# A change to a kernel

A Trainium2 kernel in raw Bass. Each change is traced through the code before it is run; then its result is given, and at the end why.

## The inputs

The reference program's inputs, by name, type and shape:

~~~text
L0_attn_x: float32 [8, 512, 256]
L0_attn_qw: float32 [256, 256]
L0_attn_qb: float32 [256]
L0_attn_kw: float32 [256, 256]
L0_attn_vw: float32 [256, 256]
L0_attn_vb: float32 [256]
L0_attn_ow: float32 [256, 256]
L0_attn_ob: float32 [256]
L0_attn_lna_w: float32 [256]
L0_attn_lnb_w: float32 [256]
L0_attn_lnc_w: float32 [16]
L0_attn_lnd_w: float32 [16]
L0_attn_lqw: float32 [16, 16]
L0_attn_lqb: float32 [16]
L0_attn_lkw: float32 [16, 16]
L0_attn_lkb: float32 [16]
L0_attn_lvw: float32 [16, 16]
L0_attn_lvb: float32 [16]
L0_ffn_router_weight: float32 [32, 256]
L0_ffn_router_bias: float32 [32]
L0_ffn_gate_w: float32 [32, 128, 256]
L0_ffn_up_w: float32 [32, 128, 256]
L0_ffn_down_w: float32 [32, 256, 128]
L0_ffn_shared_gate_w: float32 [256, 256]
L0_ffn_shared_up_w: float32 [256, 256]
L0_ffn_shared_down_w: float32 [256, 256]
~~~

## The kernel

This version passes the check below. Parts that the changes do not touch are left out, as marked.

~~~python
import itertools
from contextlib import ExitStack
import numpy as np
import concourse.bass as bass
from concourse import mybir
F32 = mybir.dt.float32
BF16 = mybir.dt.bfloat16
I32 = mybir.dt.int32
U16 = mybir.dt.uint16
U32 = mybir.dt.uint32
ALU = mybir.AluOpType
ACT = mybir.ActivationFunctionType
AX = mybir.AxisListType
P = 128
BATCH, CTX, D = 8, 512, 256
HEADS, HD = 16, 16
ROWS = 16
TOKENS = BATCH * CTX
TT = TOKENS // P
REST = (CTX - ROWS) // ROWS
E, I, TOPK = 32, 128, 4
GROUPS, GSIZE, TOPG = 4, 8, 2
PAIRS = TOKENS * TOPK
KC = D // P
# ... lines 25 to 29 left out
CAP = TOKENS + P
SPARE = E * CAP
CAP_TILES = CAP // P
USED_MOST = (PAIRS + E * (P - 1)) // P
GROUPS_OF_TILES = [(1, 5), (5, 9), (9, 17), (17, 25), (25, 32)]
PARTS = [(1, 9), (9, 17), (17, 32)]
# ... lines 36 to 42 stand in the diff
PART = 11
LATER = [(a, a + PART) for a in range(FIXED, USED_MOST, PART)]
assert LATER[-1][1] == USED_MOST
# ... lines 46 to 54 stand in the diff
SHARED = TT // 2
UNITS = []
for _q in range(SHARED // 2):
    _a, _b = 2 * _q, 2 * _q + 1
    _last = [("down", _a - 2), ("down", _a - 1)] if _q else []
    if _q < SHARED // 2 - 1:
        UNITS += [("gate", _a), *_last, ("up", _a), ("gate", _b), ("up", _b)]
# ... lines 62 to 92 stand in the diff
ROW_AT = {}
for _name, _n in ROW_PARTS:
# ... lines 95 to 103 left out
def build_program(nc, x, qkvo, gate_up, down, sh_gate_up, sh_down, router, rows, cols, local, out,
                  tokens_dram, pairs_dram):
    ctx = ExitStack()
    with ctx:
        def sb(name, shape, dt=F32):
            return ctx.enter_context(nc.sbuf_tensor(name, shape, dt))
        def sem(name):
            return ctx.enter_context(nc.semaphore(name))
        two_banks = [ctx.enter_context(nc.psum_tensor(f"two_banks{i}", [P, 2, 512], F32)) for i in range(4)]
        bank = [two_banks[i // 2][:, i % 2, :] for i in range(8)]
        gu_w = sb("gu_w", [P, E, KC, 2 * I])
# ... lines 115 to 118 left out
        slots_dram = nc.dram_tensor("slots_dram", (SPARE + P, ROW), F32).ap()
        gu_flat = gu_w[:, :].rearrange("p e c i -> p (e c i)")
# ... lines 121 to 125 left out
        def by_expert(first, k):
            at = first + sum(spans[:k])
            return routed[:, at:at + spans[k]].rearrange("p (e t) -> p e t", e=E)
# ... lines 129 to 135 stand in the diff
        ident = sb("ident", [P, P])
# ... lines 137 to 143 left out
        wts = sb("wts", [P, TT, TOPK])
        slot_i = sb("slot_i", [P, TT * TOPK], I32)
# ... lines 146 to 152 stand in the diff
        def row(name):
# ... lines 154 to 157 left out
        work = routing[:, 4 * TT * E:].rearrange("p (m n) -> p m n", m=3)
        def piece(k, n=1):
# ... lines 160 to 164 left out
        def att(k, n=1):
            return scratch[:, 2 * TT * E + TT * E // 2 + k * D:2 * TT * E + TT * E // 2 + (k + n) * D]
        work_flat = work[:, :, :].rearrange("p m n -> p (m n)")
        def att_w(k, n=1):
# ... lines 169 to 176 stand in the diff
        iota_g = sb("iota_g", [P, GROUPS])
        iota_u = sb("iota_u", [P, 2])
        ecol = sb("ecol", [P, 8])
        loopb = sb("loopb", [P, 26 * D])
        def lb(k, n=1):
            return loopb[:, k * D:(k + n) * D]
        xg = lb(0, 17)[:, 0:RING * (D + 4)].rearrange("p (r d) -> p r d", d=D + 4)
        more = work[:, 1:3, :].rearrange("p a n -> p (a n)")
        yb = [more[:, k * D:(k + 1) * D] for k in range(OUTS)]
        silu = att(0).rearrange("p (r n) -> p r n", r=2)
        hid = att(1).rearrange("p (r n) -> p r n", r=2)
        hidT = att(2).rearrange("p (r n) -> p r n", r=2)
# ... lines 189 to 195 stand in the diff
        att_mem_b = dn_w[:, 16:18, :].rearrange("p e d -> p (e d)")
# ... lines 197 to 203 left out
        ones_f = lb(23, 3)[:, 4 * P:5 * P]
        at_a, at_b, at_c = att(0), att(1), att(2)
# ... lines 206 to 211 stand in the diff
        q_cur = att_w(11).rearrange("p (c t) -> p c t", c=KC)
# ... lines 213 to 224 left out
        gu_in = [sem(f"gu_in{h}") for h in range(2)]
        dn_in = [sem(f"dn_in{h}") for h in range(2)]
        shared_w_in = sem("shared_w_in")
        blank_made = sem("blank_made")
        blanked = sem("blanked")
# ... lines 230 to 234 left out
        xn_turned = sem("xn_turned")
# ... lines 236 to 246 left out
        blanks_known = sem("blanks_known")
        spare_made = sem("spare_made")
        slots_ready = sem("slots_ready")
        staged = sem("staged")
        moved = [sem(f"moved{r}") for r in range(RING)]
        ecol_ready = sem("ecol_ready")
        table_turned = sem("table_turned")
        tables_ready = sem("tables_ready")
# ... lines 255 to 266 left out
        up_done = sem("up_done")
# ... lines 268 to 271 left out
        pair_added = sem("pair_added")
# ... lines 273 to 280 left out
        early_turn_ps = [bank[0][:, 0:D].rearrange("p (c t) -> p c t", c=KC),
                         bank[7][:, 0:D].rearrange("p (c t) -> p c t", c=KC)]
# ... lines 283 to 289 stand in the diff
        logit_0_ps = bank[7][:, D:D + E]
# ... lines 291 to 298 left out
        def _(sp):
            sp.dma_start(x_sb[:, 0, :], x[:, 0:ROWS, :]).then_inc(att_x_in, 16)
            sp.dma_start(row_sb[:, 0:FIRST_ROWS], rows[:, 0:FIRST_ROWS].to_broadcast([P, FIRST_ROWS])).then_inc(ob_in, 16)
            for g, (a, b) in enumerate(GROUPS_OF_TILES):
                sp.dma_start(x_sb[:, a:b, :].rearrange("p j d -> p (j d)"),
                             x_rest[:, :, (a - 1) * D:(b - 1) * D]).then_inc(x_in[g], 16)
                if g == 0:
                    sp.dma_start(rt_w[:, :, :], router).then_inc(router_in, 16)
            sp.dma_start(row_sb[:, FIRST_ROWS:], rows[:, FIRST_ROWS:].to_broadcast([P, ROW_LEN - FIRST_ROWS])
                         ).then_inc(small_in, 16)
            sp.dma_start(sgu_w[:, :, :, :], sh_gate_up).then_inc(shared_w_in, 16)
            sp.dma_start(sdn_w[:, :, :], sh_down).then_inc(shared_w_in, 16)
# ... lines 311 to 356 stand in the diff
                rows_at.clear()
# ... lines 358 to 361 left out
            sp.wait_ge(parts_scattered, 1)
            def store(a, b):
                if a == 0:
                    sp.dma_start(out[:, 0:ROWS, :], x_sb[:, 0, :]).then_inc(stored, 16)
# ... lines 366 to 368 left out
            for n in range(TT):
                if n >= LOADS:
                    sp.wait_ge(tile_summed, n - LOADS + 1)
# ... lines 372 to 382 left out
        def _(pool):
            made = [0]
            def const(ins):
                made[0] += 1
                ins.then_inc(consts_made, 1)
                pool.wait_ge(consts_made, made[0])
            const(pool.memset(half[:, :], -0.5))
            const(pool.memset(ident[:, :], 0.0))
            const(pool.affine_select(ident[:, :], ident[:, :], [[-1, P]], ALU.not_equal, 1.0, base=0,
                                     channel_multiplier=1))
# ... lines 393 to 400 left out
            for mask, n, width in ((head_mask, HEADS // 2, HD), (quad_mask, 4, 32)):
                const(pool.memset(mask[:, :], 1.0))
                const(pool.affine_select(mask[:, :], mask[:, :], [[-width, n]], ALU.is_ge, 0.0, base=0,
# ... lines 404 to 412 stand in the diff
                q = batch_mask[32 * g:32 * g + 32]
                const(pool.affine_select(q[:, 0, :], q[:, 0, :], [[0, ROWS]], ALU.is_ge, MASKED, base=ROWS - 1,
                                         channel_multiplier=-1))
                const(pool.affine_select(q[:, 1, :], q[:, 1, :], [[0, ROWS]], ALU.is_ge, MASKED, base=-ROWS,
                                         channel_multiplier=1))
# ... lines 418 to 424 left out
            const(pool.iota(pair_ids[:, :], [[1, TT * TOPK]], base=0, channel_multiplier=TT * TOPK))
            const(pool.affine_select(lower[:, :], ones_b[:, :], [[1, P]], ALU.is_gt, 0.0, base=0,
# ... lines 427 to 432 stand in the diff
            assert made[0] == N_CONSTS
            for what in ROOTS[3:]:
                inverse_root(what)
# ... lines 436 to 442 stand in the diff
                pool.wait_ge(staged, 2 * n + 2)
                for k in range(TOPK):
                    r = n % MOVES * TOPK + k
                    at = t * TOPK + k
                    pool.indirect_dma_start(out=slots_dram,
                                            out_offset=bass.IndirectOffsetOnAxis(ap=slot_i[:, at:at + 1], axis=0),
                                            in_=xg[:, r, 0:ROW], in_offset=None).then_inc(moved[r], 16)
                    pool.memset(pause[:, n * TOPK + k:n * TOPK + k + 1], 0.0)
            def scatter(u):
                pool.wait_ge(y_ready, u + 1)
                pool.indirect_dma_start(out=pairs_dram,
                                        out_offset=bass.IndirectOffsetOnAxis(
                                            ap=xg[:, u % RING, D:ROW].bitcast(I32), axis=0),
                                        in_=yb[u % OUTS], in_offset=None, bounds_check=PAIRS - 1,
# ... lines 457 to 463 stand in the diff
                    scatter(u)
# ... lines 465 to 469 left out
        def _(act):
            act.dma_start(col_sb[:, :], cols).then_inc(attw_in, 16)
            act.dma_start(local_sb[:, :, :], local).then_inc(attw_in, 16)
            def normalise(n, t):
                if n >= 4:
                    act.wait_ge(xn_turned, n - 3)
# ... lines 476 to 498 left out
            def units(a, b):
                for unit, j in UNITS[a:b]:
                    if unit == "gate":
                        act.wait_ge(gate_done, j + 1)
                        wait_if(act, pair_hid_ready, j)
                        act.activation(pair_silu, gate_ps, ACT.Silu).then_inc(pair_silu_done, 1)
                    elif unit == "down":
                        act.wait_ge(pair_y_done, j + 1)
                        act.activation(pair_kept_in[j], pair_y_ps.rearrange("p i d -> p (i d)"), ACT.Copy
                                       ).then_inc(pair_kept, 1)
# ... lines 509 to 527 left out
            for step in range(ATT_STEPS):
# ... lines 529 to 544 left out
                if step + 1 in LOGIT_STEPS:
                    act.wait_ge(att_pe, step + 1)
                    act.activation(at_T[:, :, :].rearrange("p c t -> p (c t)"), att_ps[1][:, 0:D], ACT.Copy
                                   ).then_inc(att_ready, 1)
                if step - 1 in LOGIT_STEPS:
                    act.wait_ge(att_pe, step + 1)
# ... lines 551 to 556 left out
            units(BEFORE_TURN, BEFORE_LOGITS)
            load_table(ACT.Sigmoid)
# ... lines 559 to 572 stand in the diff
            def gate(u):
                act.wait_ge(gu_done, u + 1)
                wait_if(act, hid_ready, u - 1)
                act.activation(silu[:, u % 2, 0:I], bank[2 + u % 2][:, 0:I], ACT.Silu).then_inc(silu_done, 1)
# ... lines 577 to 584 stand in the diff
                keep_x(a + 1)
# ... lines 586 to 590 left out
                        keep_y(u - 2)
# ... lines 592 to 598 stand in the diff
        def _(pe):
            pe.wait_ge(consts_made, 3)
            def turn(n):
# ... lines 602 to 607 left out
                ins.then_inc(xn_turned, 1)
            def logits(n, o):
                pe.wait_ge(xnT_ready, n + 1)
                for c in range(KC):
                    ins = pe.matmul(o, xnT[:, n, c, :], rt_w[:, c, :], start=(c == 0), stop=(c == KC - 1),
                                    skip_group_check=True)
                ins.then_inc(logits_done, 1)
            def logits_of_tile(n):
                part, at = [(k, n + 1 - a) for k, (a, b) in enumerate(PARTS) if a <= n + 1 < b][0]
                logits(n, logit_ps[part][:, at * E:(at + 1) * E])
            def rank(part):
                pe.wait_ge(hot_ready, part + 1)
                if part < len(PARTS):
                    a, b = PARTS[part]
                    pe.matmul(rank_ps[part], ones_b[:, :], prefix[part][:, :, 0:b - a].rearrange("p e t -> p t e"), start=True,
# ... lines 623 to 631 stand in the diff
                ins.then_inc(rank_done, 1)
            for n in range(TT - 1):
# ... lines 634 to 638 left out
                if n == RANK_EARLY:
                    pe.wait_ge(consts_made, N_CONSTS)
# ... lines 641 to 647 left out
            def units(a, b):
                for unit, j in UNITS[a:b]:
                    if unit == "gate":
                        if j == 0:
                            pe.wait_ge(shared_w_in, 32)
                        wait_if(pe, pair_silu_done, j)
                        if j == SHARED - 2:
                            pe.wait_ge(xnT_ready, TT)
                        gate_or_up(j, sgu_w[:, :, :, 0:I], gate_ps).then_inc(gate_done, 1)
                    elif unit == "up":
                        wait_if(pe, pair_hid_ready, j)
                        gate_or_up(j, sgu_w[:, :, :, I:2 * I], up_ps).then_inc(up_done, 1)
                    else:
                        q, h = divmod(j, 2)
                        pe.wait_ge(pair_hid_ready, 2 * q + 2)
                        if j == 0:
                            pe.wait_ge(scores_done, len(PARTS))
                        wait_if(pe, pair_kept, j)
                        for i in range(2):
                            for m in range(2):
                                t = (2 * h + i) * P
# ... lines 669 to 674 stand in the diff
                step[0] += 1
# ... lines 676 to 681 stand in the diff
            for m, src in enumerate((at_a, at_b)):
# ... lines 683 to 757 left out
            logits(TT - 1, logit_0_ps)
# ... lines 759 to 769 stand in the diff
                for c in range(KC):
                    ins = pe.transpose(turn_ps[u % 2][:, c, :], xg[:, u % RING, c * P:(c + 1) * P], ident[:, :])
                ins.then_inc(x_turned, 1)
            def gate_up_of(u, eid):
# ... lines 774 to 780 stand in the diff
                wait_if(pe, hid_ready, u - 1)
# ... lines 782 to 785 left out
            def turn_hid(u):
                pe.wait_ge(hid_ready, u + 1)
                wait_if(pe, hidT_ready, u - 1)
                pe.transpose(bank[4 + u % 2][:, 0:P], hid[:, u % 2, 0:I], ident[:, :]).then_inc(hid_turned, 1)
            def down_of(u, eid):
                pe.wait_ge(hidT_ready, u + 1)
                if u == 0:
                    pe.wait_ge(dn_in[0], 16)
                    pe.wait_ge(dn_in[1], 16)
                    pe.wait_ge(pair_kept, SHARED)
# ... lines 796 to 800 left out
            def part(a, end):
                ids = {}
                def load_ids(u):
# ... lines 804 to 810 stand in the diff
                load_ids(a)
                turn_x(a)
                load_ids(a + 1)
# ... lines 814 to 823 stand in the diff
                turn_hid(end - 1)
# ... lines 825 to 830 left out
        def _(dve):
            done = [0]
            def seq(ins):
                done[0] += 1
                ins.then_inc(dve_seq, 1)
                dve.wait_ge(dve_seq, done[0])
# ... lines 837 to 873 left out
            def chosen(a, b, nth, work):
# ... lines 875 to 919 left out
                masked = work[:, 0, 0:n * E].rearrange("p (t e) -> p t e", e=E)
# ... lines 921 to 926 stand in the diff
                    k = nth - 1
# ... lines 928 to 934 left out
            def slots_of(a, b, nth, counts, start, chosen_of):
                n = b - a
                placed_ab = placed3[:, a:b]
                dve.wait_ge(rank_done, nth)
# ... lines 939 to 944 left out
                seq(ins)
# ... lines 946 to 964 stand in the diff
            def units(a, b):
                for unit, j in UNITS[a:b]:
                    if unit == "up":
                        q, m = divmod(j, 2)
                        dve.wait_ge(pair_silu_done, j + 1)
                        dve.wait_ge(up_done, j + 1)
                        wait_if(dve, pair_y_done, 2 * q)
                        dve.tensor_tensor(pair_hid[:, m, :], pair_silu, up_ps, ALU.mult).then_inc(pair_hid_ready, 1)
            def add_pairs(where, at):
                for j in ADD_AT.get((where, at), []):
                    dve.wait_ge(pair_kept, j + 1)
                    dve.wait_ge(staged, 2 * (2 * j + 2))
                    if j < SHARED - 1:
                        x_of = x_sb[:, 2 * j + 1:2 * j + 3, :].rearrange("p t d -> p (t d)")
                        dve.tensor_tensor(x_of, x_of, pair_kept_in[j], ALU.add).then_inc(pair_added, 1)
                    else:
                        dve.tensor_tensor(x_sb[:, TT - 1, :], x_sb[:, TT - 1, :], pair_kept_in[j][:, 0:D], ALU.add)
                        seq(dve.tensor_tensor(x_sb[:, 0, :], x_sb[:, 0, :], pair_kept_in[j][:, D:], ALU.add))
                        dve.sem_inc(pair_added, 1)
            def from_pe():
                pes[0] += 1
                for step in range(ahead[0], pes[0]):
                    units(*UNITS_FROM[step:step + 2])
# ... lines 988 to 995 stand in the diff
                pes[0] += 1
# ... lines 997 to 1014 left out
            dve.wait_ge(consts_made, N_CONSTS)
# ... lines 1016 to 1022 stand in the diff
                next_of(0)
# ... lines 1024 to 1027 left out
            dve.scalar_tensor_tensor(shift[:, a:b], mv[:, a:b, 0:1].rearrange("p t a -> p (t a)"), -1.0,
                                     rstd[:, a:b], ALU.mult, ALU.mult).then_inc(norm_ready, 1)
# ... lines 1030 to 1138 left out
            seq(dve.tensor_scalar(var_e[:, 0:1], mv[:, 0, 1:2], EPS, None, ALU.add))
            newton(rstd[:, 0:1], var_e[:, 0:1], hst[:, 6, 0:1])
# ... lines 1141 to 1179 stand in the diff
                a, b = HALVES[h]
                k, op = divmod(part, 3)
                if k < TOPK and op == 0:
                    seq(dve.tensor_tensor(tmp3[:, a:b], placed3[:, a:b], top8[:, a:b, k:k + 1].to_broadcast([P, b - a, E]),
                                          ALU.is_equal))
                elif k < TOPK and op == 1:
                    seq(dve.tensor_tensor(tmp3[:, a:b], tmp3[:, a:b], sc3[:, a:b], ALU.mult))
                elif k < TOPK:
                    seq(dve.tensor_reduce(wts[:, a:b, k:k + 1], tmp3[:, a:b], AX.X, ALU.add))
                elif op == 0:
                    seq(dve.tensor_reduce(sum4[:, a:b], wts[:, a:b, :], AX.X, ALU.add))
                    seq(dve.tensor_scalar(sum4[:, a:b], sum4[:, a:b], 1e-20, None, ALU.add))
                else:
                    seq(dve.reciprocal(sum4[:, a:b], sum4[:, a:b]))
                    seq(dve.tensor_scalar(sum4[:, a:b], sum4[:, a:b], ROUTE_SCALE, None, ALU.mult))
                    seq(dve.tensor_tensor(wts[:, a:b, :], wts[:, a:b, :],
                                          sum4[:, a:b].unsqueeze(2).to_broadcast([P, b - a, TOPK]), ALU.mult))
# ... lines 1197 to 1201 left out
            def keep_hid(u):
                dve.wait_ge(hid_turned, u + 1)
                wait_if(dve, y_done, u - 1)
# ... lines 1205 to 1215 stand in the diff
            used_parts(dve, slots, part)
            for n in range(0, TT, 2):
                for k in range(TOPK):
                    for i, m in enumerate((n, n + 1)):
                        if k == 0:
                            dve.wait_ge(pairs_in[m % LOADS], 16 * (m // LOADS + 1))
                        else:
                            dve.wait_ge(added, n * (TOPK - 1) + 2 * (k - 1) + i + 1)
# ... lines 1224 to 1229 left out
def kernel(**inputs):
# ... lines 1231 to 1236 left out
    gate_up = np.concatenate([a["gate_w"], a["up_w"]], axis=1).transpose(0, 2, 1)
# ... lines 1238 to 1262 left out
~~~

## The check

Each version is built for the chip and then run in the instruction-level simulator with its race detector on. The run must end, and the outputs must be finite and agree with the reference within bounds. A version can fail by a data race, a semaphore race, a deadlock, NaN or inf, wrong values, a read of memory that it has not written, or a refusal by the build. The simulator fills memory that was never written with NaN and refuses most reads of bytes that still belong to an earlier tile.

## Change 1, to the kernel above

~~~diff
--- before.py
+++ after.py
@@ -36,7 +36,7 @@
 HALVES = [(0, 16), (16, 32)]
 OUT_GROUPS = [(0, 1), (1, 9), (9, 17), (17, 25), (25, 28), (28, 30), (30, 32)]
 LOADS = 8
-N_CONSTS = 30
+N_CONSTS = 31
 MAGIC = float(0x5f3759df)
 HUGE = 3e38
 FIXED = 137
@@ -46,9 +46,11 @@
 MOVES = 4
 RING = MOVES * TOPK
 ROW = D + 1
-BLANK_ROWS = 2 * P
+EARLY = 32
+assert EARLY <= (PARTS[1][1] - 1) * TOPK - E * (P - 1) // P
 OUTS = 8
 EIDS = 4
+TABLE = 160
 ATT_STEPS = 4 + 6 * ITERATIONS - 1 + 2
 LOGIT_STEPS = [4 + 6 * it + 2 for it in range(ITERATIONS)]
 ROOTS = [1, GROUPS_OF_TILES[0], 1, *GROUPS_OF_TILES[1:4]]
@@ -62,31 +64,36 @@
     else:
         UNITS += [*_last, ("gate", _a), ("up", _a), ("gate", _b), ("up", _b), ("down", _a), ("down", _b)]
 UNITS_AT = [2, 2, 2, 2]
-UNITS_AT += [2, 2, 2, 3, 1, 1]
-UNITS_AT += [2, 1, 2, 2, 1, 1]
-UNITS_AT += [1, 1, 2, 2, 1, 2, 1]
+UNITS_AT += [2, 2, 2, 3, 2, 2]
+UNITS_AT += [1, 2, 2, 2, 1, 1]
+UNITS_AT += [1, 1, 2, 2, 0, 1, 1]
 assert len(UNITS_AT) == ATT_STEPS
 UNITS_FROM = [sum(UNITS_AT[:_i]) for _i in range(ATT_STEPS + 1)]
 UNITS_AT_OF = [max(i for i in range(ATT_STEPS) if UNITS_FROM[i] <= UNITS.index(("down", j))) for j in range(SHARED)]
 BEFORE_TURN = UNITS_FROM[-1] + 2
 BEFORE_LOGITS = BEFORE_TURN + 2
 assert BEFORE_LOGITS == UNITS.index(("gate", SHARED - 2))
-ROUTE_AT = {0: [(1, 0), (1, 1)], 1: [(1, 2), (1, 3)], 2: [(1, 4)], 3: [(1, 5), (1, 6)],
-            4: [(2, 0)], 5: [(2, 1)], 6: [(2, 2)], 7: [(2, 3)], 8: [(2, 4)], 9: [(2, 5), (2, 6)]}
-RANK_AT = {step + 1: part for step, pieces in ROUTE_AT.items() for part, piece in pieces if piece == 4}
+ROUTE_AT = {0: [(1, 0), (1, 1)], 1: [(1, 2), (1, 3)], 2: [(1, 4), (1, 5)], 3: [(1, 6), (1, 7)],
+            4: [(2, 0)], 5: [(2, 1)], 6: [(2, 2)], 7: [(2, 3)], 8: [(2, 4)], 9: [(2, 5)], 10: [(2, 6)], 11: [(2, 7)]}
+RANK_AT = {step + 1: part for step, pieces in ROUTE_AT.items() for part, piece in pieces if piece == 5}
+TABLE_AT = 12
+TABLE_STEP = 5
 EARLY_STAGE = {14: 0, 18: 1, 22: 2, 26: 3}
 RANK_EARLY = 18
-SCATTER_US, FIRST_US, ATT_US, STEP_US = 5.2, 47.0, 62.0, 5.5
+SCATTER_US, FIRST_US, LANDING_US = 5.1, 46.5, 5.0
+STEP_US = [60, 64, 73, 81, 88, 95, 99, 104, 110, 117, 122, 126, 129, 133, 139, 143, 146, 149, 154, 161, 165, 169, 172]
+assert len(STEP_US) == ATT_STEPS
+def att_step(us, least=0):
+    steps = [i for i in range(least, ATT_STEPS) if STEP_US[i] >= us]
+    return ("att", steps[0]) if steps else ("tail", 0)
 STAGE_AT = {}
 for _n in range(MOVES, TT - 1):
-    _us = FIRST_US + SCATTER_US * _n - 9.6
-    _at = max(int((_us - ATT_US) / STEP_US), 0)
-    STAGE_AT.setdefault(("att", _at) if _at < ATT_STEPS else ("tail", 0), []).append(_n)
+    STAGE_AT.setdefault(att_step(FIRST_US + SCATTER_US * (_n - MOVES + 1) + LANDING_US), []).append(_n)
+KEPT_IN_XNT = 12
 ADD_AT = {}
 for _j in range(SHARED):
-    _at = max(int((FIRST_US + SCATTER_US * (2 * _j + 1) - 7.0 - ATT_US) / STEP_US), 2 + UNITS_AT_OF[_j])
-    ADD_AT.setdefault(("att", _at) if _at < ATT_STEPS else ("tail", 0), []).append(_j)
-KEPT_IN_XNT = 12
+    _at = att_step(FIRST_US + SCATTER_US * (2 * _j + 2 - MOVES) + LANDING_US + 3.0, 2 + UNITS_AT_OF[_j])
+    ADD_AT.setdefault(("tail", 1) if _j >= KEPT_IN_XNT else _at, []).append(_j)
 ROW_PARTS = [("ob", D), ("bias", E), ("lna", D), ("lnb", D), ("lqb", HD), ("lkb", HD), ("lvb", HD), ("lnc", HD),
              ("lnd", HD)]
 FIRST_ROWS = D + E
@@ -129,7 +136,7 @@
         hot = [by_expert(0, k) for k in range(len(PARTS))]
         prefix = [by_expert(sum(spans), k) for k in range(len(PARTS))]
         resets = [by_expert(2 * sum(spans), 0), by_expert(2 * sum(spans), 0), by_expert(2 * sum(spans) - spans[1], 2)]
-        blank = gu_flat[:, 24 * D:24 * D + 2 * ROW].rearrange("p (j d) -> p j d", d=ROW)
+        blank = sb("blank", [P, ROW])
         row_sb = sb("row_sb", [P, ROW_LEN])
         col_sb = sb("col_sb", [P, 4])
         rt_w = sb("rt_w", [P, KC, E])
@@ -146,7 +153,8 @@
         pause = sb("pause", [P, TT * TOPK], BF16)
         pair_ids = sb("pair_ids", [P, TT * TOPK], I32)
         used = sb("used", [1, 4], I32)
-        tables = sb("tables", [1, 4 * P], I32)
+        tables = sb("tables", [1, 2, TABLE], I32)
+        chunk = sb("chunk", [P, 3, E + 1])
         blank_at = sb("blank_at", [1, E], I32)
         first_slot = sb("first_slot", [P, E])
         next_slot = sb("next_slot", [P, E])
@@ -169,8 +177,8 @@
             return work_flat[:, k * D:(k + n) * D]
         load4 = gu_w[:, 0:2 * LOADS].rearrange("p (s e) c i -> p s (e c i)", s=LOADS
                                                ).rearrange("p s (k d) -> p s k d", k=TOPK)
-        small = sb("small", [P, 7, TT * GROUPS])
-        e_row = sb("e_row", [P, 8, E])
+        small = sb("small", [P, 7, TT * GROUPS // 2])
+        e_row = sb("e_row", [P, 9, E])
         top8 = sb("top8", [P, TT, 8])
         lower = sb("lower", [P, P], BF16)
         ones_b = sb("ones_b", [P, P], BF16)
@@ -189,7 +197,7 @@
         xT = att(3, 2).rearrange("p (r c t) -> p r c t", r=2, c=KC)
         pair_silu = lb(17, 2)
         pair_kept_in = [xnT[:, 2 * j:2 * j + 2].rearrange("p n c t -> p (n c t)") for j in range(KEPT_IN_XNT)] + [
-            att_w(5, 2), att_w(9, 2), att(3, 2), lb(23, 2)]
+            att_w(0, 2), att_w(2, 2), lb(23, 2), lb(17, 2)]
         pair_hid = lb(19, 4).rearrange("p (m t) -> p m t", m=2)
         table_out = sb("table_out", [P, 16])
         att_mem = dn_w[:, 0:16, :].rearrange("p e d -> p (e d)")
@@ -206,6 +214,7 @@
         at_d = sb("at_d", [P, D])[:, :]
         inT = att(3, 2).rearrange("p (m c t) -> p m c t", m=2, c=KC)
         at_T = att(5).rearrange("p (c t) -> p c t", c=KC)
+        late_work = att(5)[:, 0:3 * E].rearrange("p (m n) -> p m n", m=3)
         prob = att_w(0, 2)
         probT = att_w(2, 2).rearrange("p (j t) -> p j t", j=4)
         att_out = att_w(8, 3).rearrange("p (i n) -> p i n", i=3)
@@ -283,7 +292,8 @@
         logit_ps = [bank[4], bank[5], bank[6]]
         rank_ps = [bank[1][:, 0:8 * E], bank[1][:, 8 * E:16 * E], bank[1][:, 0:15 * E], bank[1][:, 0:E]]
         total_ps = bank[1][:, 15 * E:16 * E]
-        table_ps = bank[5][0:1, 0:4 * P]
+        early_total_ps = bank[1][:, 0:E]
+        table_ps = bank[1][0:1, :].rearrange("p (k n) -> p k n", k=4)
         att_ps = [bank[4], bank[5], bank[7], bank[0]]
         gate_ps, up_ps = bank[2], bank[3]
         pair_y_ps = bank[6].rearrange("p (i d) -> p i d", i=2)
@@ -311,46 +321,58 @@
             sp.dma_start(w4[:, :, :, :], qkvo).then_inc(w4_in, 16)
             sp.dma_start(dn_w[:, 18:E], down[:, 18:E]).then_inc(dn_in[1], 16)
             sp.wait_ge(blank_made, 2)
-            sp.dma_start(slots_dram[SPARE:SPARE + P, :], blank[:, 0, :]).then_inc(spare_made, 16)
-            sp.wait_ge(blanks_known, 1)
-            for first in range(0, E, 4):
-                _, starts = nc.values_load_multi_w_load_instructions(
-                    blank_at[0:1, first:first + 4], engines=(mybir.EngineType.SP,), min_val=0, max_val=SPARE - BLANK_ROWS,
-                    skip_runtime_bounds_check_because="a slot of an expert that is followed by P or more rows of its own")
-                for at in starts:
-                    sp.dma_start(slots_dram[bass.ds(at, BLANK_ROWS), :].rearrange("(p j) d -> p (j d)", j=2),
-                                 blank[:, :, :].rearrange("p j d -> p (j d)")).then_inc(blanked, 16)
-            sp.wait_ge(blanked, 16 * E)
-            sp.wait_ge(spare_made, 16)
-            sp.wait_ge(xn_turned, TT - 1)
+            sp.dma_start(slots_dram[SPARE:SPARE + P, :], blank[:, :]).then_inc(spare_made, 16)
+            sp.wait_ge(slots_ready, len(PARTS))
             for m in range(2):
                 e = slice(8 * m, 8 * m + 8)
                 sp.dma_start(gu_w[:, e], gate_up[:, e]).then_inc(gu_in[0], 16)
+            sp.wait_ge(up_done, 10)
+            sp.wait_ge(pair_added, 10)
+            sp.dma_start(gu_w[:, 16:26], gate_up[:, 16:26]).then_inc(gu_in[1], 16)
             sp.wait_ge(norm_ready, len(GROUPS_OF_TILES) + 1)
             sp.dma_start(dn_w[:, 0:18], down[:, 0:18]).then_inc(dn_in[0], 16)
+            sp.wait_ge(up_done, SHARED - 2)
+            sp.wait_ge(pair_added, KEPT_IN_XNT)
+            sp.dma_start(gu_w[:, 26:E - 2], gate_up[:, 26:E - 2]).then_inc(gu_in[1], 16)
             sp.wait_ge(up_done, SHARED)
-            sp.wait_ge(pair_added, KEPT_IN_XNT)
-            for m in range(2, 4):
-                e = slice(8 * m, 8 * m + 8)
-                sp.dma_start(gu_w[:, e], gate_up[:, e]).then_inc(gu_in[1], 16)
+            sp.dma_start(gu_w[:, E - 2:], gate_up[:, E - 2:]).then_inc(gu_in[1], 16)
+            sp.wait_ge(spare_made, 16)
+            blanks_at = {}
+            def make_blank(e):
+                if e == 0:
+                    sp.wait_ge(blanks_known, 1)
+                first = e // EIDS * EIDS
+                if first not in blanks_at:
+                    _, blanks_at[first] = nc.values_load_multi_w_load_instructions(
+                        blank_at[0:1, first:first + EIDS], engines=(mybir.EngineType.SP,), min_val=0, max_val=SPARE - P,
+                        skip_runtime_bounds_check_because="a slot of an expert that is followed by P or more rows of its own")
+                sp.dma_start(slots_dram[bass.ds(blanks_at[first][e % EIDS], P), :], blank[:, :]).then_inc(blanked, 16)
             rows_at = {}
             def load_row(u):
                 first = u // EIDS * EIDS
                 if first not in rows_at:
                     _, rows_at[first] = nc.values_load_multi_w_load_instructions(
-                        tables[0:1, 2 * P + first:2 * P + first + EIDS], engines=(mybir.EngineType.SP,), min_val=0,
+                        tables[0:1, 1, first:first + EIDS], engines=(mybir.EngineType.SP,), min_val=0,
                         max_val=SPARE, skip_runtime_bounds_check_because="clamped to the spare rows where the table is made")
                 return rows_at[first][u % EIDS]
             def load_tile(u):
-                if u >= RING:
+                if u < RING:
+                    sp.wait_ge(moved[u], 16 * len(range(u, TT * TOPK, RING)))
+                else:
                     sp.wait_ge(x_turned, u - RING + 1)
                     sp.wait_ge(scattered[(u - RING) % OUTS], 16 * ((u - RING) // OUTS + 1))
                 sp.dma_start(xg[:, u % RING, 0:ROW], slots_dram[bass.ds(load_row(u), P), :]).then_inc(xg_in[u % RING], 16)
             sp.wait_ge(tables_ready, 1)
-            for r in range(RING):
-                sp.wait_ge(moved[r], 16 * len(range(r, TT * TOPK, RING)))
+            for n in range((PARTS[1][1] - 1) * TOPK - RING, (PARTS[1][1] - 1) * TOPK):
+                sp.wait_ge(moved[n % RING], 16 * (n // RING + 1))
             for u in range(FIXED):
+                if u == EARLY:
+                    sp.wait_ge(blanked, 16 * E)
+                    sp.wait_ge(tables_ready, 2)
                 load_tile(u)
+                if EARLY // 2 <= u < EARLY:
+                    for e in range(2 * u - EARLY, 2 * u - EARLY + 2):
+                        make_blank(e)
             for k in range(OUTS):
                 sp.wait_ge(scattered[k], 16 * len(range(k, FIXED, OUTS)))
             def part(a, b):
@@ -404,9 +426,8 @@
                                          channel_multiplier=1))
                 const(pool.affine_select(mask[:, :], mask[:, :], [[width, n]], ALU.is_ge, 0.0, base=width - 1,
                                          channel_multiplier=-1))
-            pool.memset(blank[:, :, 0:D], 0.0).then_inc(blank_made, 1)
-            pool.iota(blank[:, :, D:ROW].rearrange("p j a -> p (j a)").bitcast(I32), [[0, 2]], base=PAIRS,
-                      channel_multiplier=0).then_inc(blank_made, 1)
+            pool.memset(blank[:, 0:D], 0.0).then_inc(blank_made, 1)
+            pool.iota(blank[:, D:ROW].bitcast(I32), [[0, 1]], base=PAIRS, channel_multiplier=0).then_inc(blank_made, 1)
             inverse_root(ROOTS[0])
             const(pool.memset(batch_mask[:, :, :], 0.0))
             for g in range(4):
@@ -427,6 +448,7 @@
                                      channel_multiplier=-1))
             inverse_root(ROOTS[2])
             const(pool.memset(e_row[:, :, :], 0.0))
+            const(pool.memset(chunk[:, :, :], 0.0))
             for k in (0, 2):
                 const(pool.memset(resets[k], 1.0))
                 const(pool.memset(resets[k][:, :, 0:1], 0.0))
@@ -436,7 +458,6 @@
             for n in range(TT):
                 t = (n + 1) % TT
                 if t == 0:
-                    pool.wait_ge(blanked, 16 * E)
                     pool.wait_ge(slots_ready, len(PARTS) + 1)
                 else:
                     pool.wait_ge(slots_ready, 1 + [a <= t < b for a, b in PARTS].index(True))
@@ -457,7 +478,7 @@
                                         oob_is_err=False).then_inc(scattered[u % OUTS], 16)
             for u in range(FIXED):
                 scatter(u)
-            pool.wait_ge(tables_ready, 1)
+            pool.wait_ge(tables_ready, 2)
             slots = pool.value_load(used[0:1, 0:1], min_val=0, max_val=USED_MOST)
             def part(a, b):
                 for u in range(a, b):
@@ -559,14 +580,13 @@
             act.wait_ge(logits_done, TT)
             scores(0, 1, logit_0_ps)
             load_table(ACT.Silu)
-            units(BEFORE_LOGITS, len(UNITS))
             for n in STAGE_AT.get(("tail", 0), []):
                 stage(n)
+            units(BEFORE_LOGITS, BEFORE_LOGITS + 4)
             stage(TT - 1)
+            units(BEFORE_LOGITS + 4, len(UNITS))
             def keep_x(u):
                 act.wait_ge(x_turned, u + 1)
-                if u == 0:
-                    act.wait_ge(pair_added, SHARED - 1)
                 if u >= 2:
                     act.wait_ge(gu_done, u - 1)
                 act.activation(xT[:, u % 2], turn_ps[u % 2], ACT.Copy).then_inc(xT_ready, 1)
@@ -577,8 +597,6 @@
             def keep_y(u):
                 act.wait_ge(y_done, u + 1)
                 wait_if(act, scattered[u % OUTS], 16 * (u // OUTS))
-                if u == 0:
-                    act.wait_ge(pair_added, SHARED - 2)
                 act.activation(yb[u % OUTS], y_ps(u), ACT.Copy).then_inc(y_ready, 1)
             def part(a, b):
                 keep_x(a)
@@ -592,7 +610,7 @@
                 for u in range(b - 2, b):
                     keep_y(u)
             part(0, FIXED)
-            act.wait_ge(tables_ready, 1)
+            act.wait_ge(tables_ready, 2)
             slots = act.value_load(used[0:1, 0:1], min_val=0, max_val=USED_MOST)
             used_parts(act, slots, part)
         @block.tensor
@@ -623,9 +641,9 @@
                               stop=False, skip_group_check=True)
                     ins = pe.matmul(rank_ps[part], lower[:, :], hot[part][:, :, 1:].rearrange("p e t -> p t e"), start=False,
                                     stop=True, skip_group_check=True)
-                    if part == len(PARTS) - 1:
-                        ins = pe.matmul(total_ps, ones_b[:, :], prefix[part][:, :, b - a], start=True, stop=True,
-                                        skip_group_check=True)
+                    if part:
+                        ins = pe.matmul(early_total_ps if part == 1 else total_ps, ones_b[:, :], prefix[part][:, :, b - a],
+                                        start=True, stop=True, skip_group_check=True)
                 else:
                     pe.matmul(rank_ps[part], lower[:, :], hot_0[:, :], start=True, stop=True, skip_group_check=True)
                     ins = pe.matmul(total_ps, ones_b[:, :], hot_0[:, :], start=True, stop=True, skip_group_check=True)
@@ -669,6 +687,11 @@
                                 ins = pe.matmul(pair_y_ps[:, i, :], pair_hid[:, m, t:t + P], sdn_w[:, m, :], start=(m == 0),
                                                 stop=(m == 1))
                         ins.then_inc(pair_y_done, 1)
+            def turn_table(nth):
+                pe.wait_ge(ecol_ready, nth)
+                for c in range(2 * nth):
+                    ins = pe.matmul(table_ps[:, c, :], ecol[:, c:c + 1], ident[:, :], start=True, stop=True)
+                ins.then_inc(table_turned, 1)
             step = [0]
             def after_dve():
                 units(*UNITS_FROM[step[0]:step[0] + 2])
@@ -676,6 +699,8 @@
                 pe.wait_ge(att_ready, step[0])
                 if step[0] in RANK_AT:
                     rank(RANK_AT[step[0]])
+                if step[0] == TABLE_AT + 1:
+                    turn_table(1)
             after_dve()
             pe.wait_ge(attw_in, 32)
             pe.wait_ge(scores_done, len(PARTS))
@@ -759,11 +784,8 @@
             units(BEFORE_LOGITS, BEFORE_LOGITS + 4)
             rank(len(PARTS))
             units(BEFORE_LOGITS + 4, len(UNITS))
-            pe.wait_ge(ecol_ready, 1)
-            for c in range(4):
-                ins = pe.matmul(table_ps[:, c * P:(c + 1) * P], ecol[:, c:c + 1], ident[:, :], start=True, stop=True)
-            ins.then_inc(table_turned, 1)
             pe.wait_ge(tables_ready, 1)
+            pe.wait_ge(blanks_known, 1)
             def turn_x(u):
                 pe.wait_ge(xg_in[u % RING], 16 * (u // RING + 1))
                 wait_if(pe, xT_ready, u - 1)
@@ -774,7 +796,7 @@
                 pe.wait_ge(xT_ready, u + 1)
                 if u == 0:
                     pe.wait_ge(gu_in[0], 32)
-                    pe.wait_ge(gu_in[1], 32)
+                    pe.wait_ge(gu_in[1], 48)
                     pe.wait_ge(pair_silu_done, SHARED)
                 elif u == 1:
                     pe.wait_ge(pair_hid_ready, SHARED)
@@ -804,7 +826,7 @@
                     first = u // EIDS * EIDS
                     if first not in ids:
                         _, ids[first] = nc.values_load_multi_w_load_instructions(
-                            tables[0:1, first:first + EIDS], engines=(mybir.EngineType.PE,), min_val=0, max_val=E - 1,
+                            tables[0:1, 0, first:first + EIDS], engines=(mybir.EngineType.PE,), min_val=0, max_val=E - 1,
                             skip_runtime_bounds_check_because="clamped to E - 1 where the table is made")
                 def eid(u):
                     return ids[u // EIDS * EIDS][u % EIDS]
@@ -814,10 +836,14 @@
                 turn_x(a + 1)
                 for u in range(a, end):
                     gate_up_of(u, eid(u))
+                    if u == TABLE_STEP:
+                        turn_table(2)
                     if u > a:
                         turn_hid(u - 1)
                     if u > a + 1:
                         down_of(u - 2, eid(u - 2))
+                    if u == TABLE_STEP:
+                        pe.wait_ge(tables_ready, 2)
                     if u + 2 < end:
                         load_ids(u + 2)
                         turn_x(u + 2)
@@ -921,6 +947,7 @@
                 for t in range(a, b):
                     ins = dve.match_replace(masked[:, t - a, :], top8[:, t, :], sel3[:, t - a, :], -HUGE)
                 seq(ins)
+                yield
                 if a == 0:
                     dve.tensor_scalar(hot_0[:, :], masked[:, 0, :], -HUGE, None, ALU.is_equal).then_inc(hot_ready, 1)
                 else:
@@ -946,19 +973,74 @@
                 dve.tensor_scalar(slot_i[:, a * TOPK:b * TOPK].rearrange("p (t k) -> p t k", k=TOPK), top8[:, a:b, 0:TOPK],
                                   -1.0, None, ALU.add).then_inc(slots_ready, 1)
                 yield
+            passed2 = e_row[:, 5:9, :].rearrange("p k e -> p (k e)")
             placed = sel
             placed3 = placed.rearrange("p (t e) -> p t e", e=E)
             pieces = [itertools.chain(chosen(*PARTS[k], k + 1, early_work), slots_of(*PARTS[k], k + 1, rank_ps[k], first_slot,
                                                                                    hot[k][:, :, 1:].rearrange("p e t -> p t e")))
                       for k in range(len(PARTS))]
-            pieces.append(itertools.chain(chosen(0, 1, len(PARTS) + 1, work),
+            pieces.append(itertools.chain(chosen(0, 1, len(PARTS) + 1, late_work),
                                           slots_of(0, 1, len(PARTS) + 1, rank_ps[-1], next_slot,
                                                    hot_0[:, :].unsqueeze(1))))
             def next_of(part):
                 next(pieces[part])
-            def know_blanks():
+            def know_next():
                 seq(dve.tensor_tensor(next_slot[:, :], total_ps, first_slot[:, :], ALU.add))
-                dve.tensor_scalar(blank_at[0:1, :], next_slot[0:1, :], -1.0, None, ALU.add).then_inc(blanks_known, 1)
+            total, number, counts, ends, step = (e_row[:, k, :] for k in range(5))
+            number = number.bitcast(I32)
+            before, taken = chunk[:, 0, :], chunk[:, 1, :]
+            def passed_by(columns):
+                n = len(columns)
+                passed, steps = (e_row[:, 5, :], e_row[:, 6, :]) if n == 1 else (passed2[:, 0:E * n], passed2[:, E * n:2 * E * n])
+                passed = passed.rearrange("p (c e) -> p c e", e=E)
+                steps = steps.rearrange("p (c e) -> p c e", e=E)
+                for c in columns:
+                    ins = dve.tensor_tensor(passed[:, c, :], ends, iota_u[:, c:c + 1].to_broadcast([P, E]), ALU.is_le)
+                seq(ins)
+                seq(dve.tensor_tensor(steps, passed, step.unsqueeze(1).to_broadcast([P, n, E]), ALU.mult))
+                dve.tensor_reduce(ecol[:, 4:4 + n], passed, AX.X, ALU.add)
+                seq(dve.tensor_reduce(ecol[:, 6:6 + n], steps, AX.X, ALU.add))
+                seq(dve.tensor_scalar(ecol[:, 0:n], ecol[:, 4:4 + n], float(E - 1), None, ALU.min))
+            def early_counts():
+                seq(dve.tensor_copy(number, early_total_ps))
+                seq(dve.tensor_scalar(number, number, 7, None, ALU.logical_shift_right))
+                seq(dve.tensor_copy(counts, number))
+            def early_table():
+                seq(dve.tensor_tensor_scan(ends, chunk[:, 2, 0:E], counts, 0.0, ALU.add, ALU.add))
+                seq(dve.tensor_scalar(step, counts, -1.0, float(CAP_TILES), ALU.mult, ALU.add))
+                seq(dve.tensor_scalar(before[:, 1:], ends, float(EARLY), None, ALU.min))
+                seq(dve.tensor_tensor(taken[:, 0:E], before[:, 1:], before[:, 0:E], ALU.subtract))
+                passed_by([0])
+                seq(dve.tensor_tensor(ecol[:, 1:2], ecol[:, 6:7], iota_u[:, 0:1], ALU.add))
+                dve.tensor_scalar(ecol[:, 1:2], ecol[:, 1:2], float(SPARE // P), None, ALU.min).then_inc(ecol_ready, 1)
+            def keep_early_table():
+                dve.wait_ge(table_turned, 1)
+                dve.tensor_copy(tables[0:1, 0, 0:EARLY], table_ps[:, 0, 0:EARLY])
+                dve.tensor_scalar(tables[0:1, 1, 0:EARLY], table_ps[:, 1, 0:EARLY], float(P), None, ALU.mult
+                                  ).then_inc(tables_ready, 1)
+            def late_table():
+                seq(dve.tensor_tensor(total, total_ps, next_slot[:, :], ALU.add))
+                dve.tensor_scalar(blank_at[0:1, :], total[0:1, :], -1.0, None, ALU.add).then_inc(blanks_known, 1)
+                seq(dve.scalar_tensor_tensor(number, total, float(P - 1), first_slot[:, :], ALU.add, ALU.subtract))
+                seq(dve.tensor_scalar(number, number, 7, None, ALU.logical_shift_right))
+                seq(dve.tensor_copy(counts, number))
+                seq(dve.tensor_tensor_scan(ends, chunk[:, 2, 0:E], counts, 0.0, ALU.add, ALU.add))
+                seq(dve.tensor_copy(used[0:1, 0:1], ends[0:1, E - 1:E]))
+                seq(dve.scalar_tensor_tensor(step, counts, -1.0, taken[:, 1:], ALU.mult, ALU.add))
+                seq(dve.tensor_scalar(step, step, float(CAP_TILES), None, ALU.add))
+                seq(dve.scalar_tensor_tensor(ends, ends, float(EARLY), before[:, 1:], ALU.add, ALU.subtract))
+                passed_by([0, 1])
+                seq(dve.scalar_tensor_tensor(ecol[:, 2:4], ecol[:, 6:8], taken[:, 0:1], iota_u[:, :], ALU.add, ALU.add))
+                dve.tensor_scalar(ecol[:, 2:4], ecol[:, 2:4], -float(EARLY), float(SPARE // P), ALU.add, ALU.min
+                                  ).then_inc(ecol_ready, 1)
+            def keep_late_table():
+                dve.wait_ge(table_turned, 2)
+                late = TABLE - P
+                dve.tensor_copy(tables[0:1, 0, EARLY:P], table_ps[:, 0, EARLY:])
+                dve.tensor_copy(tables[0:1, 0, P:], table_ps[:, 1, 0:late])
+                dve.tensor_scalar(tables[0:1, 1, EARLY:P], table_ps[:, 2, EARLY:], float(P), None, ALU.mult)
+                dve.tensor_scalar(tables[0:1, 1, P:], table_ps[:, 3, 0:late], float(P), None, ALU.mult
+                                  ).then_inc(tables_ready, 1)
             pes, exps, ahead = [0], [0], [0]
             def to_pe(ins):
                 ins.then_inc(att_ready, 1)
@@ -988,8 +1070,14 @@
                     add_pairs("att", step)
                     for part, piece in ROUTE_AT.get(step, []):
                         next_of(part)
-                        if (part, piece) == (2, 5):
-                            know_blanks()
+                        if (part, piece) == (1, 6):
+                            early_counts()
+                        elif (part, piece) == (2, 6):
+                            know_next()
+                    if step == TABLE_AT:
+                        early_table()
+                    elif step == TABLE_AT + 1:
+                        keep_early_table()
                 ahead[0] = pes[0]
                 dve.wait_ge(att_pe, pes[0])
             def by_scalar():
@@ -1016,7 +1104,7 @@
             seq(dve.memset(hot[0][:, :, 0], 0.0))
             next_of(0)
             shifts(*GROUPS_OF_TILES[3])
-            for _ in range(4):
+            for _ in range(5):
                 next_of(0)
             add_bias(4)
             for _ in range(2):
@@ -1141,39 +1229,19 @@
             dve.scalar_tensor_tensor(shift[:, 0:1], mv[:, 0, 0:1], -1.0, rstd[:, 0:1], ALU.mult, ALU.mult
                                      ).then_inc(norm_ready, 1)
             units(UNITS_FROM[-1], BEFORE_LOGITS)
+            add_pairs("tail", 0)
             unit = BEFORE_LOGITS
             for _ in range(4):
                 next_of(3)
                 units(unit, unit + 1)
                 unit += 1
             next_of(3)
+            next_of(3)
             units(unit, len(UNITS))
             next_of(3)
             next_of(3)
-            rest, number, counts, ends = (e_row[:, k, :] for k in range(4))
-            number = number.bitcast(I32)
-            passed, counted = e_row[:, 4:6, :], e_row[:, 6:8, :]
-            seq(dve.tensor_tensor(rest, total_ps, next_slot[:, :], ALU.add))
-            seq(dve.scalar_tensor_tensor(number, rest, float(P - 1), first_slot[:, :], ALU.add, ALU.subtract))
-            seq(dve.tensor_scalar(number, number, 7, None, ALU.logical_shift_right))
-            seq(dve.tensor_copy(counts, number))
-            seq(dve.memset(rest, 0.0))
-            seq(dve.tensor_tensor_scan(ends, rest, counts, 0.0, ALU.add, ALU.add))
-            dve.tensor_copy(used[0:1, 0:1], ends[0:1, E - 1:E])
-            for c in range(2):
-                ins = dve.tensor_tensor(passed[:, c, :], ends, iota_u[:, c:c + 1].to_broadcast([P, E]), ALU.is_le)
-            seq(ins)
-            seq(dve.tensor_tensor(counted, passed, counts.unsqueeze(1).to_broadcast([P, 2, E]), ALU.mult))
-            dve.tensor_reduce(ecol[:, 4:6], passed, AX.X, ALU.add)
-            seq(dve.tensor_reduce(ecol[:, 6:8], counted, AX.X, ALU.add))
-            dve.tensor_scalar(ecol[:, 0:2], ecol[:, 4:6], float(E - 1), None, ALU.min)
-            seq(dve.scalar_tensor_tensor(ecol[:, 2:4], ecol[:, 4:6], float(CAP_TILES), ecol[:, 6:8], ALU.mult, ALU.subtract))
-            seq(dve.tensor_tensor(ecol[:, 2:4], ecol[:, 2:4], iota_u[:, :], ALU.add))
-            dve.tensor_scalar(ecol[:, 2:4], ecol[:, 2:4], float(SPARE // P), None, ALU.min).then_inc(ecol_ready, 1)
-            dve.wait_ge(table_turned, 1)
-            dve.tensor_copy(tables[0:1, 0:2 * P], table_ps[:, 0:2 * P])
-            dve.tensor_scalar(tables[0:1, 2 * P:], table_ps[:, 2 * P:], float(P), None, ALU.mult).then_inc(tables_ready, 1)
-            add_pairs("tail", 0)
+            late_table()
+            add_pairs("tail", 1)
             sum4 = small[:, 6, 0:TT]
             def weights(part):
                 h, part = divmod(part, 3 * TOPK + 2)
@@ -1205,11 +1273,13 @@
                 dve.tensor_copy(hidT[:, u % 2, 0:P], bank[4 + u % 2][:, 0:P]).then_inc(hidT_ready, 1)
             def part(a, end):
                 for u in range(a, end):
+                    if u == TABLE_STEP:
+                        keep_late_table()
                     hidden(u)
                     if u > a:
                         keep_hid(u - 1)
-                    if 4 <= u < 4 + 2 * (3 * TOPK + 2):
-                        weights(u - 4)
+                    if 8 <= u < 8 + 2 * (3 * TOPK + 2):
+                        weights(u - 8)
                 keep_hid(end - 1)
             part(0, FIXED)
             slots = dve.value_load(used[0:1, 0:1], min_val=0, max_val=USED_MOST)
~~~

### Trace

1. Hunks in order.
- Constants: `N_CONSTS` 31, `EARLY` 32, `TABLE` 160, `UNITS_AT`, `ROUTE_AT`, `RANK_AT` on piece 5, `STAGE_AT`, `ADD_AT`.
- Buffers: `blank` becomes its own tensor, `tables` is [1,2,160], `chunk` is new, `small` is halved, `e_row` has 9 rows. `pair_kept_in` 12..15 move and `late_work` is in `att(5)`.
- PSUM: `early_total_ps` and `table_ps` in bank 1.
- SP: `gu_w` loads are split, blanks are written between tile loads, and 32 tiles load early.
- Pool: one more const, and the `blanked` wait goes.
- ACT: tail order changes, and two `pair_added` waits go.
- PE: `turn_table(1)` and `turn_table(2)`. DVE: early and late tables, and `keep_late_table` at u = 5.

2. Constants and space. Pool gains one `const(...)`, for `chunk`, giving 31. Bytes per partition: blank +1028, tables -768, chunk +396, small -1792, e_row +128, so the total falls by 1008. The largest part has 15 tiles, and 15*4 = 60 fits in 64. The uses of `small` inside `chosen` are left out.

3. Are there always 32 full early tiles? Parts 0 and 1 hold 16 tiles, so 64 tiles' worth of pairs. Flooring 32 experts loses less than 32, leaving at least 33. The assert checks 32 <= 64 - 31.

4. Early table values. `ends` is the running sum of floors. For tile u of expert x, the row is u + sum over e<x of (33 - counts[e]), which `ecol[:, 6:7]` plus `iota_u` gives. Correct.

5. Late table values. `step[e]` = 33 - counts[e] + taken[e+1], which looks shifted by one. With `taken[:, 0:1]` added, the sum is taken[0..x], and -32 removes the start. The wanted row is 33x + taken[x] + (u - start[x]), with start[x] = 32 + sum over e<x of (counts - taken). Both agree. `taken[:, 32]` is zero from the memset. `before[:, 0]` is zero too. Past the last expert the row reaches at least the spare tile and is clamped. `USED_MOST` is 159, so the last group 156..159 fits in 160.

6. e_row overlap. Rows 0..4 hold total, number, counts, ends, step. With n = 2, `passed2` puts passed in rows 5-6 and steps in 7-8. With n = 1 rows 5 and 6 are used. No overlap. The name `step` is local in `from_pe`, so its loop does not alter the outer AP.

7. Generator counts. A yield is added before `hot_ready`, so hot moves from piece 4 to 5 and there are 8 pieces. Part 0 gets 1+5+2, parts 1 and 2 get 0..7, part 3 gets 4+1+1+2 = 8.

8. Bank 1. `rank(1)` writes columns 256:512 and the early total 0:32, over `rank_ps[0]`, whose pieces finish before DVE raises `hot_ready` for part 1. `early_counts` runs after piece 6 has waited on `rank_done`. `rank(2)` needs `hot_ready` 3, later in DVE order. `know_next` reads `total_ps` at index 10, and `turn_table(1)` waits for `ecol_ready` from index 12. `rank(3)` waits on `hot_ready` 4, after `keep_early_table`. No open accumulation is cut by a clear, which the Trainium skill's PSUM page says would give silent wrong sums.

9. Could PE step 13 wait on DVE work deferred by `by_scalar`? `LOGIT_STEPS` are 6, 12, 18, and ACT takes `att_pe` 12 and 14. With DVE taking 13, its `from_pe` runs range(11, 13), including index 12, before waiting. Thus `ecol_ready` comes first. Index 13 waits on `table_turned` 1, which PE reaches at step 13. The call list itself is left out, but the ACT lines agree.

10. `turn_table(2)` at u = 5. PE has passed `xT_ready` 6, so the turned tile 5 is consumed. Tile 7 is turned only after `pe.wait_ge(tables_ready, 2)`. DVE waits `table_turned` 2 before `hidden(5)`. PE meanwhile needs `hid_ready` 5 and `hidT_ready` 4, both given by u = 4. No cycle. `turn_ps` is defined in left-out lines; the odd step suits bank 1. Before `turn_x(0)`, PE waits `blanks_known`, raised after the `total_ps` read.

11. SP tile loads. n runs 48..63, each waiting `moved[n % 16]` for 64, four moves per slot, which covers n = 0..15, tiles 1..16. Load u < 16 then waits `moved[u]` for 128, all eight moves. Slots 12..15 include tile 0's move, which needs `slots_ready` 4 and `staged` 64. Blanks for u = 16..31 are e = 0..31. Load 32 waits `blanked` 512 and `tables_ready` 2. Each blank starts at the expert's true end and runs 128 rows; CAP = 4096+128 keeps it inside. Early tiles lie below it and moves write other rows, so order between them is unneeded.

12. `gu_w` loads. Experts 16..25 coincide, if `xnT` fills 16..31, with tiles 1..20, pairs 0..9: `up_done` 10 and `pair_added` 10. Experts 26..29 match pairs 10..13: `up_done` 14, adds 12. The last two wait `up_done` 16. Experts 0..15 wait `slots_ready` 3, after all early routing; that implies scores, logits and 31 turns. `gu_in[1]` gets three DMAs and PE waits for 48.

13. Add order. `pair_added` 10 must mean pairs 0..9. The steps come out 4, 5, 7, 8, 10, 10, 13, 14, 17, 18, 21, then tail 0 for pair 11. Ordered. Pair 9 needs stage 19, at step 14; pair 10 needs stage 21, at 16; pair 11 needs 23, at 18. Stage 20 at step 14 needs the part-2 slots, ready at DVE index 11. All precede.

14. Removed ACT waits. `keep_x` guarded `att(3, 2)`, no longer a pair buffer. `keep_y` guarded `att_w(5, 2)` and `att_w(9, 2)`; `yb` is work rows 1 and 2, while pairs 12 and 13 now sit in row 0. Pair 15 takes `lb(17, 2)`, which is `pair_silu`; its ACT copy follows `pair_y_done` 16, hence the last multiply. `late_work` keeps tile 0's scratch off row 0. The last readers of `prob`, `probT` and `at_T` are partly left out, though units 40 and 41 come after all attention steps.

15. Tail order. DVE's tail-0 add needs stage 23 and `pair_kept` 12, both earlier on ACT. ACT does gates 14 and 15, then stage 31, then downs 14 and 15. PE does `rank(3)` between them, fed by the sixth `next_of(3)`. DVE adds 12..15 after `late_table`. No circle.

16. Weighing: no printed line gives a failure. The riskiest new access is the early read of `slots_dram` while later moves and blanks are in flight. It is closed by the `moved` waits for 64 and by the floor count in `early_counts`. The remaining risk is in the scratch reuse inside left-out lines. The forecast is that the check will be passed.

Verdict before the run: it passes the check (chance of passing: 77 in 100).

### Result

The version passed the check. It also gave the right result on a Trainium2 chip.

## Why change 1 passed

A near version deadlocked:

~~~text
DeadlockException: Deadlock detected!
simulate(): machine quiescent with 40 timeline(s) still parked — deadlock:
  Core 0: DVE waits for ACT, ACT waits for PL, PL waits for DVE.
  The program has branches, so an instruction said to be still to come may never run.
  Core 0: DVE is stuck at I-11410 (EventSemaphore, just before kernel.py:1050): pair_silu_done (Sem193) is 0 and must be >= 1. ACT I-3386 (Activation, kernel
~~~

From that version to this one (the hunks that bear on the fault; 6 others are left out):

~~~diff
--- before.py
+++ after.py
@@ -1101,5 +1105,5 @@
             next_of(0)
             shifts(*GROUPS_OF_TILES[3])
-            for _ in range(4):
+            for _ in range(5):
                 next_of(0)
             add_bias(4)
~~~

The change adds a `yield` in `chosen` before `hot_ready`, so each part now has 8 pieces. The easiest break is a call list one `next_of` short. For part 0 the passing version calls 1 + 5 + 2 = 8, because `for _ in range(5):` precedes `add_bias(4)`. The eighth piece carries `.then_inc(slots_ready, 1)`.

The near version had the same `yield` but `range(4)`, so part 0 got 7 calls. `slots_ready` stayed 0 and Pool stopped at its wait for part 0. `STAGE_AT` puts stage 4 at attention step 0: 46.5 + 5.1 + 5.0 = 56.6, at most `STEP_US[0]` of 60. That stage likely waits for Pool's first move; its body is left out. ACT therefore never ran the first `gate` unit, and DVE parked with `pair_silu_done` at 0, needing 1. This is the message's circle, DVE to ACT to PL to DVE. The printed part of the message does not name Pool's semaphore, so `slots_ready` follows from the code.

The deciding rule comes from the code: every generator must be advanced to the piece whose increment another engine awaits. The six other hunks between the two versions are not printed, so nothing is said of them here.

The trace in hindsight. The forecast was right. Step 7 decided it: it counted 8 pieces and matched them with "Part 0 gets 1+5+2", the call that the near version lacked. It did not follow the increment through Pool and stage 4 to ACT. The pass settles for the simulator the doubts left in steps 2, 9, 10, 12 and 14, which rested partly on left-out lines: the uses of `small`, the `from_pe` call list, `turn_ps`, the place of `xnT`, and the last readers of the attention scratch.

To carry over. When a `yield` is added to a generator that carries semaphore increments, recount the `next` calls for every part, and check that the piece raising each awaited semaphore runs before the engine blocks on work behind that wait.
